# A change to a kernel

A Trainium2 kernel in Tile. Each change is traced through the code before it is run; then its result is given, and at the end why.

## The kernel

This version passes the check below. Parts that the changes do not touch are left out, as marked.

~~~python
import math
from contextlib import ExitStack
import numpy as np
import concourse.bass as bass
import concourse.tile as tile
from concourse import mybir
from concourse.masks import make_identity
from concourse._compat import with_exitstack
F32 = mybir.dt.float32
AF = mybir.ActivationFunctionType
ALU = mybir.AluOpType
AX = mybir.AxisListType
PSUM = bass.MemoryType.PSUM
P = 128
EPS = 1e-5
NUM_HEADS = 16
HEAD_DIM = 32
N_GROUP = 4
TOPK_GROUP = 2
TOP_K = 2
# ... lines 21 to 57 left out
):
    nc = tc.nc
    B, S, D = x.shape
    NE, _, INTER = w_up.shape
    HID = shared_up.shape[1]
    NT = S // P
    NK = D // P
    NI = INTER // P
    NH = HID // P
    NGRP = NUM_HEADS // 4
    SCALE = 1.0 / math.sqrt(HEAD_DIM)
    GSZ = NE // N_GROUP
    HALF = S // 2
    T = B * S
    I32, U32 = mybir.dt.int32, mybir.dt.uint32
    const = ctx.enter_context(tc.tile_pool(name="const", bufs=1))
    small = ctx.enter_context(tc.tile_pool(name="small", bufs=4))
    sh = ctx.enter_context(tc.tile_pool(name="sh", bufs=1))
    ps_s = ctx.enter_context(tc.tile_pool(name="ps_s", bufs=2, space=PSUM))
    ps_o = ctx.enter_context(tc.tile_pool(name="ps_o", bufs=4, space=PSUM))
    dram = ctx.enter_context(tc.tile_pool(name="dram", bufs=1, space=bass.MemoryType.DRAM))
    sb = ctx.enter_context(tc.tile_pool(name="sb", bufs=1))
    until_routed = ExitStack()
    at = until_routed.enter_context(tc.tile_pool(name="at", bufs=1))
    REGION = T + P
    NTILES = (TOP_K * T) // P + NE - 1
    W, NUMBER = D + 2 * NE, D + NE
    table = dram.tile([NE * REGION + P, W], F32, name="table")
    x_rows = dram.tile([T, D], F32, name="x_rows")
    sums = [dram.tile([T + P, D], F32, name=f"sums_{i}") for i in range(2)]
    def load_rows(src, b, name):
        t = sh.tile([P, NT, D], F32, tag="x", name=f"{name}_{b}")
        for i in range(NT):
            nc.sync.dma_start(t[:, i, :], src[b, i * P : (i + 1) * P, :])
        return t
    xs, res = {0: load_rows(x, 0, "x")}, {}
    none = sb.tile([P, W], F32, name="none")
    nc.vector.memset(none, 0.0)
    nc.gpsimd.iota(none[:, NUMBER : NUMBER + 1], pattern=[[0, 1]], base=T, channel_multiplier=1,
                   allow_small_or_imprecise_dtypes=True)
    numbers = sb.tile([P, B * NT], F32, name="numbers")
    nc.gpsimd.iota(numbers, pattern=[[P, B * NT]], base=0, channel_multiplier=1,
                   allow_small_or_imprecise_dtypes=True)
    experts_ = sb.tile([P, NE], F32, name="experts")
    nc.gpsimd.iota(experts_, pattern=[[1, NE]], base=0, channel_multiplier=0,
                   allow_small_or_imprecise_dtypes=True)
    ident = const.tile([P, P], F32, name="ident")
# ... lines 105 to 140 left out
    pe = at.tile([P, S], F32, name="pe")
# ... lines 142 to 144 left out
    wuq, buq = content_weights(w_uq, b_uq, "uq")
    for t in (wuq, buq, wqr, bqr):
        nc.vector.tensor_scalar(t, t, SCALE, None, ALU.mult)
    wuv = at.tile([P, D], F32, name="wuv")
    nc.sync.dma_start(wuv, w_uv)
    buv = at.tile([P, NK], F32, name="buv")
    with nc.allow_non_contiguous_dma(reason="a bias of 2 KB, once"):
        nc.sync.dma_start(buv, b_uv.rearrange("(m p) -> p m", p=P))
    wo = chunked(w_o, "wo", at)
    bo = on_all_partitions(b_o, "bo")
    wr = chunked(w_router_t, "wr", at)
    ebias = on_all_partitions(e_bias, "ebias")
    tri = const.tile([P, NE, NE], F32, name="tri")
    nc.vector.memset(tri, 0.0)
    for i in range(1, NE):
# ... lines 160 to 165 stand in the diff
    nc.vector.memset(ones, 1.0)
    nc.vector.memset(counts[0], 0.0)
    earlier = const.tile([P, P], F32, name="earlier")
    nc.gpsimd.memset(earlier, 1.0)
    nc.gpsimd.affine_select(
        out=earlier, in_=earlier, pattern=[[1, P]], compare_op=ALU.is_gt, fill=0.0,
        base=0, channel_multiplier=-1,
    )
    eR = const.tile([P, NE], F32, name="eR")
    nc.gpsimd.iota(eR, pattern=[[REGION, NE]], base=0, channel_multiplier=0,
                   allow_small_or_imprecise_dtypes=True)
    def norm_stats(rows, name, by_scalar=False):
        n = len(rows)
        mv = small.tile([P, n, 2], F32, tag="mv", name=f"mv_{name}")
        for i, r in enumerate(rows):
            st = small.tile([P, 6], F32, tag="st", name=f"st_{name}_{i}")
            nc.vector.bn_stats(st, r)
            nc.vector.bn_aggr(mv[:, i, :], st)
        rstd = small.tile([P, n], F32, tag="rstd", name=f"rstd_{name}")
        if by_scalar:
            nc.scalar.activation(rstd, mv[:, :, 1], AF.Sqrt, bias=eps_t)
            nc.vector.reciprocal(rstd, rstd)
            return shift(mv, rstd, name)
        var = small.tile([P, n], F32, tag="var", name=f"var_{name}")
        nc.vector.tensor_scalar(var, mv[:, :, 1], EPS, None, ALU.add)
        t = small.tile([P, n], F32, tag="newton", name=f"newton_{name}")
        nc.vector.tensor_scalar(
            t.bitcast(I32), var.bitcast(I32), 1, None, ALU.logical_shift_right
        )
        nc.vector.tensor_scalar(
            rstd.bitcast(I32), t.bitcast(I32), -1.0, float(0x5F3759DF), ALU.mult, ALU.add
        )
        nc.vector.tensor_scalar(var, var, -0.5, None, ALU.mult)
        for _ in range(3):
            nc.vector.tensor_tensor(t, rstd, rstd, ALU.mult)
            nc.vector.tensor_tensor(t, t, var, ALU.mult)
            nc.vector.scalar_tensor_tensor(rstd, t, 1.5, rstd, ALU.add, ALU.mult)
        return shift(mv, rstd, name)
    def shift(mv, rstd, name):
        off = small.tile(list(rstd.shape), F32, tag="off", name=f"off_{name}")
        nc.vector.scalar_tensor_tensor(off, mv[:, :, 0], -1.0, rstd, ALU.mult, ALU.mult)
        return rstd, off
    def normalize(dst, src, rstd, off, i):
        nc.scalar.activation(
            dst, src, AF.Identity, bias=off[:, i : i + 1], scale=rstd[:, i : i + 1]
        )
    def turn_rows(rows, dstT, i, name):
        pt = ps_o.tile([P, NK, P], F32, tag="o", name=f"pt_{name}_{i}")
        for k in range(NK):
            nc.tensor.transpose(pt[:, k, :], rows[:, i, k * P : (k + 1) * P], ident)
        nc.scalar.copy(dstT[:, :, i * P : (i + 1) * P], pt)
    xnT, lat, vs, kq = {}, {}, {}, {}
    def norm_x(b):
        rstd, off = norm_stats([xs[b][:, i, :] for i in range(NT)], f"a{b}")
        for i in range(NT):
# ... lines 221 to 227 stand in the diff
    def project(b, what):
        w, bias = {"ckv": (wdkv, bdkv), "cq": (wdq, bdq)}[what]
        ps = ps_o.tile([P, S], F32, tag="o", name=f"ps_{what}_{b}")
        for k in range(NK):
            nc.tensor.matmul(
                ps, lhsT=w[:, k, :], rhs=xnT[b][:, k, :], start=(k == 0), stop=(k == NK - 1)
            )
        t = at.tile([P, S], F32, tag=what, name=f"{what}_{b}")
        nc.scalar.activation(t, ps, AF.Identity, bias=bias)
        lat[b, what] = t
    def project_rope(b):
        ps = ps_o.tile([P, S], F32, tag="o", name=f"ps_rope_{b}")
        for k in range(NK):
            for s, w in enumerate((wkr, wkr, wqr, wqr)):
                nc.tensor.matmul(
                    ps[s * HEAD_DIM : (s + 1) * HEAD_DIM, :],
                    lhsT=w[:, k, :],
                    rhs=xnT[b][:, k, :],
                    start=(k == 0),
                    stop=(k == NK - 1),
                )
        half = P // 2
        for i, (what, bias) in enumerate((("kr", bkr), ("qr", bqr))):
# ... lines 251 to 254 left out
    def rope_scores(b, a):
        tiles = []
        for qt in (2 * a, 2 * a + 1):
            ps = ps_o.tile([P, S], F32, tag="o", name=f"ps_rope_{b}_{qt}")
            r0 = qt % 2 * HEAD_DIM
# ... lines 260 to 267 left out
        for qt, ps in zip((2 * a, 2 * a + 1), tiles):
            rope[b, qt] = at.tile([P, S], F32, tag="rope", name=f"rope_{b}_{qt}", bufs=NT)
            nc.scalar.copy(rope[b, qt], ps)
    def values(b, i):
        if i == 0:
            vs[b] = at.tile([P, NT, D], F32, tag="v", name=f"v_{b}")
        ps = ps_o.tile([P, D], F32, tag="o", name=f"ps_v_{b}_{i}")
        nc.tensor.matmul(
            ps, lhsT=lat[b, "ckv"][:, i * P : (i + 1) * P], rhs=wuv, start=True, stop=True
        )
        nc.scalar.copy(vs[b][:, i, :], ps)
    def heads(b, m):
        got = []
        for w, bias, c, tag in (
            (wuk, buk, lat[b, "ckv"], "k"),
            (wuq, buq, lat[b, "cq"], "q"),
        ):
            ps = ps_o.tile([P, S], F32, tag="o", name=f"ps_{tag}_{b}_{m}")
# ... lines 286 to 291 left out
    rope, probs, pTs, ctxs = {}, {}, {}, {}
    def scores(b, g):
        m, qt = divmod(g, NT)
        k, q = kq[b, m]
        tiles = []
        for h in range(4):
            if h % 2 == 0:
                tiles.append(ps_s.tile([P, 2, S], F32, tag="s", name=f"s_{b}_{g}_{h // 2}"))
            r0 = h * HEAD_DIM
# ... lines 301 to 307 left out
        pr = at.tile([P, 4, S], F32, tag="p", name=f"p_{b}_{g}", bufs=2)
        nmax = small.tile([P, 4], F32, tag="nmax", name=f"nmax_{b}_{g}")
        den = small.tile([P, 4], F32, tag="den", name=f"den_{b}_{g}")
        for h in range(4):
            nc.vector.tensor_tensor_reduce(
# ... lines 313 to 315 left out
                scale=-1.0,
# ... lines 317 to 321 left out
            nc.scalar.activation(
# ... lines 323 to 325 left out
                bias=nmax[:, h : h + 1],
                scale=-1.0,
# ... lines 328 to 330 left out
    def keys_first(b, g, a):
        m, qt = divmod(g, NT)
        if qt == 0 and a == 0:
            pTs[b, m] = at.tile([P, 4, NT, S], F32, tag="pT", name=f"pT_{b}_{m}")
        pr, _ = probs[b, g]
        for h in (2 * a, 2 * a + 1):
            pt = ps_o.tile([P, NT, P], F32, tag="o", name=f"pt_{b}_{g}_{h}")
            for c in range(NT):
                nc.tensor.transpose(pt[:, c, :], pr[:, h, c * P : (c + 1) * P], ident)
            to = pTs[b, m][:, h, :, qt * P : (qt + 1) * P]
            if h % 2 == 0:
                nc.vector.tensor_copy(to, pt)
            else:
                nc.scalar.copy(to, pt)
        if a == 1:
            del probs[b, g]
    def divide(b, g):
        pr, den = probs[b, g]
        rden = small.tile([P, 4], F32, tag="rden", name=f"rden_{b}_{g}")
        nc.vector.reciprocal(rden, den)
        for h in range(4):
            nc.gpsimd.tensor_scalar(
                pr[:, h, :], pr[:, h, :], rden[:, h : h + 1], 1.0, ALU.mult, ALU.mult
            )
    def weighted_sum(b, m):
        ps = ps_o.tile([P, S], F32, tag="o", name=f"o_{b}_{m}")
        pT = pTs.pop((b, m))
        for c in range(NT):
            for h in range(4):
                r0 = h * HEAD_DIM
                col = (4 * m + h) * HEAD_DIM
                nc.tensor.matmul(
                    ps[r0 : r0 + HEAD_DIM, :],
                    lhsT=vs[b][:, c, col : col + HEAD_DIM],
                    rhs=pT[:, h, c, :],
                    start=(c == 0),
                    stop=(c == NT - 1),
                )
        ctxs[b, m] = at.tile([P, S], F32, tag="ctx", name=f"ctx_{b}_{m}", bufs=5)
        nc.scalar.activation(ctxs[b, m], ps, AF.Identity, bias=buv[:, m : m + 1])
    ao, xT, sc_, chosen_ = {}, {}, {}, {}
    def project_out(b, i):
        if i == 0:
            ao[b] = at.tile([P, NT, W], F32, tag="ao", name=f"ao_{b}")
# ... lines 375 to 387 stand in the diff
        rstd, off = norm_stats(rows, f"o{b}")
        for i, r in enumerate(rows):
            normalize(r, r, rstd, off, i)
            xb = res[b][:, i, :]
            nc.gpsimd.tensor_tensor(xb, xb, r, ALU.add)
            r0 = b * S + i * P
            nc.sync.dma_start(x_rows[r0 : r0 + P, :], xb)
    def norm_f(b):
        rstd, off = norm_stats([res[b][:, i, :] for i in range(NT)], f"f{b}")
        for i in range(NT):
            normalize(ao[b][:, i, 0:D], res[b][:, i, :], rstd, off, i)
# ... lines 399 to 406 stand in the diff
        this = values.unsqueeze(3).to_broadcast(shape)
        gt = sb.tile(shape, F32, tag=f"gt{n}", name=f"gt_{name}")
        nc.vector.tensor_tensor(gt, other, this, ALU.is_gt)
        eq = sb.tile(shape, F32, tag=f"eq{n}", name=f"eq_{name}")
        nc.vector.tensor_tensor(eq, other, this, ALU.is_equal)
        before = tri[:, 0:n, 0:n].unsqueeze(1).to_broadcast(shape)
        nc.vector.tensor_tensor(eq, eq, before, ALU.mult)
        nc.vector.tensor_tensor(gt, gt, eq, ALU.add)
        chosen = sb.tile([P, per, n], F32, tag=f"chosen{n}", name=f"chosen_{name}", bufs=2)
# ... lines 416 to 435 stand in the diff
    def groups(b):
        sc = sc_[b]
        s = sb.tile([P, NT, NE], F32, tag="sm", name=f"s_{b}")
        nc.vector.tensor_tensor(s, sc, ebias.unsqueeze(1).to_broadcast([P, NT, NE]), ALU.add)
        assert GSZ == 4
        sg = s.rearrange("p t (g e) -> p (t g) e", e=GSZ)
        two = sb.tile([P, NT * N_GROUP, 6], F32, tag="two", name=f"two_{b}")
        nc.vector.tensor_tensor(two[:, :, 0:3], sg[:, :, 0:3], sg[:, :, 1:4], ALU.add)
        nc.vector.tensor_tensor(two[:, :, 3:5], sg[:, :, 0:2], sg[:, :, 2:4], ALU.add)
        nc.vector.tensor_tensor(two[:, :, 5:6], sg[:, :, 0:1], sg[:, :, 3:4], ALU.add)
        gs = sb.tile([P, NT, N_GROUP], F32, tag="gs", name=f"gs_{b}")
        nc.vector.tensor_reduce(gs.rearrange("p t g -> p (t g)"), two, AX.X, ALU.max)
        gm = top(gs, N_GROUP, TOPK_GROUP, NT, f"g_{b}")
        gmb = gm.rearrange("p t g -> p (t g)").unsqueeze(2).to_broadcast([P, NT * N_GROUP, GSZ])
        nc.vector.tensor_tensor(sg, sg, gmb, ALU.mult)
        nc.vector.tensor_scalar(sg, sg, 0.0, None, ALU.add)
        chosen_[b] = (s, sb.tile([P, NT, NE], F32, tag="chosen", name=f"chosen_{b}"))
    def experts(b):
        s, chosen = chosen_[b]
        best = sb.tile([P, NT, 8], F32, tag="best", name=f"best_{b}")
        where = sb.tile([P, NT, 8], U32, tag="where", name=f"where_{b}")
        for i in range(NT):
            nc.vector.max(best[:, i, :], s[:, i, :])
            nc.vector.max_index(where[:, i, :], best[:, i, :], s[:, i, :])
        nth = sb.tile([P, NT, TOP_K], F32, tag="nth", name=f"nth_{b}")
        nc.vector.tensor_copy(nth, where[:, :, 0:TOP_K])
        shape = [P, NT, NE]
        second = sb.tile(shape, F32, tag="mine", name=f"second_{b}")
        for j, t in enumerate((chosen, second)):
            nc.vector.tensor_tensor(
                t, experts_.unsqueeze(1).to_broadcast(shape),
                nth[:, :, j : j + 1].to_broadcast(shape), ALU.is_equal,
            )
        nc.vector.tensor_tensor(chosen, chosen, second, ALU.add)
    def weights(b):
        chosen = chosen_[b][1]
        comb = ao[b][:, :, D:NUMBER]
        nc.vector.tensor_tensor(comb, chosen, sc_[b], ALU.mult)
        total = sb.tile([P, NT], F32, tag="total", name=f"total_{b}")
        nc.vector.tensor_reduce(total, comb, AX.X, ALU.add)
        nc.vector.tensor_scalar(total, total, 1e-20, None, ALU.add)
        nc.vector.reciprocal(total, total)
        nc.vector.tensor_tensor(
            comb, comb, total.unsqueeze(2).to_broadcast([P, NT, NE]), ALU.mult
        )
        nc.vector.memset(ao[b][:, :, NUMBER + 1 :], 0.0)
        nc.vector.tensor_copy(
            ao[b][:, :, NUMBER : NUMBER + 1], numbers[:, b * NT : (b + 1) * NT].unsqueeze(2)
        )
    def assign(b):
        chosen = chosen_[b][1]
        cum = sb.tile([P, NT + 1, NE], F32, tag="cum", name=f"cum_{b}")
        nc.vector.memset(cum[:, 0, :], 0.0)
        for i in range(NT):
            nc.vector.tensor_tensor(cum[:, i + 1, :], cum[:, i, :], chosen[:, i, :], ALU.add)
        ps = ps_o.tile([P, S], F32, tag="o", name=f"ps_pos_{b}")
        pos = ps[:, 0 : (NT + 1) * NE].rearrange("p (t e) -> p t e", e=NE)
        nc.tensor.matmul(pos, lhsT=ones, rhs=cum, start=True, stop=False)
        nc.tensor.matmul(pos[:, 0:NT, :], lhsT=earlier, rhs=chosen, start=False, stop=True)
# ... lines 495 to 500 stand in the diff
        )
        mine = sb.tile([P, NT, NE], F32, tag="mine", name=f"mine_{b}")
        nc.vector.tensor_tensor(mine, slot, chosen, ALU.mult)
        pl = sb.tile([P, NT, TOP_K], F32, tag="place", name=f"place_{b}")
        total = sb.tile([P, NT], F32, tag="stotal", name=f"stotal_{b}")
        nc.vector.tensor_reduce(total, mine, AX.X, ALU.add)
        nc.vector.tensor_reduce(pl[:, :, 1], mine, AX.X, ALU.max)
        nc.vector.tensor_tensor(pl[:, :, 0], total, pl[:, :, 1], ALU.subtract)
        nc.vector.tensor_copy(slots[b], pl)
    def unordered(put):
        tc.declare_no_dep(put.ins, group="scatter", reason="the scatters write different rows")
        tc.add_to_no_dep_group("scatter", put.ins)
    def scatter(idx, src):
        unordered(
            nc.gpsimd.indirect_dma_start(
                out=table[:, :],
                out_offset=bass.IndirectOffsetOnAxis(ap=idx, axis=0),
# ... lines 518 to 526 left out
    def send(b, i):
        for j in range(TOP_K):
            scatter(slots[b][:, i, j : j + 1], ao[b][:, i, :])
    hT, wsu_, ysum = {}, {}, {}
    def load_wsu(b, a, i):
        if (b, a, i) not in wsu_ and 2 * b + a < 2 * B - LATE:
            wsu = sh.tile([P, NK, INTER], F32, tag="wsu", name=f"wsu_{b}_{a}_{i}", bufs=2)
# ... lines 534 to 536 left out
    def shared_up_chunk(b, a, i, late):
# ... lines 538 to 544 left out
        if i == 0:
            hT[b] = sh.tile([P, NH, HALF], F32, tag="hT", name=f"hT_{b}_{a}")
        if late:
            ps = ps_s.tile([P, 2, S], F32, tag="s", name=f"h_{b}_{a}_{i}")[:, 0, :]
        else:
            ps = ps_o.tile([P, S], F32, tag="o", name=f"h_{b}_{a}_{i}")
# ... lines 551 to 560 left out
    def shared_down_tile(b, a, t, half, finish):
# ... lines 562 to 564 left out
        for i in range(half * NH // 2, (half + 1) * NH // 2):
            nc.tensor.matmul(
                ysum[c],
                lhsT=hT[b][:, i, t * P : (t + 1) * P],
                rhs=wsd[:, i, :],
                start=(i == 0),
                stop=(i == NH - 1),
            )
        if half == 1:
            finish(ysum.pop(c), c)
    def store_shared(ps, c):
        y = sh.tile([P, D], F32, tag="ysh", name=f"ysh_{c}", bufs=2)
        nc.scalar.copy(y, ps)
        nc.sync.dma_start(sums[0][c * P : (c + 1) * P, :], y)
    UP, DOWN = 1.72, 3.43
    def shared_list(k, finish, late=False):
        b, a = divmod(k, 2)
        got = [(UP, lambda i=i: shared_up_chunk(b, a, i, late)) for i in range(NH)]
        got += [
            (DOWN, lambda t=t, i=i: shared_down_tile(b, a, t, i, finish))
            for t in range(NT // 2)
# ... lines 586 to 615 stand in the diff
        first = sb.tile([P, NE], F32, tag="sm", name="first")
# ... lines 617 to 645 stand in the diff
        xg, xgT, hg, share, to = {}, {}, {}, {}, {}
        sets = []
        for i in range(NBUF):
            sets.append((
                rt.tile([P, NK, INTER], F32, name=f"set_up_{i}"),
                rt.tile([P, NI, D], F32, name=f"set_down_{i}"),
            ))
        def fetch_rows(j):
            row = nc.sync.value_load(lists[0:1, 0, j : j + 1], min_val=0, max_val=NE * REGION)
            xg[j] = rt.tile([P, W], F32, tag="xg", name=f"xg_{j}", bufs=4)
            nc.sync.dma_start(xg[j], table[bass.ds(row, P), :])
        def fetch_weights(j):
            e = nc.sync.value_load(lists[0:1, 1, j : j + 1], min_val=0, max_val=NE - 1)
            load = nc.sync.value_load(lists[0:1, 2, j : j + 1], min_val=0, max_val=1)
            wu, wd = sets[j % NBUF]
            nc.sync.dma_start(
                wu, w_up[bass.ds(e, 1)].rearrange("o (c p) i -> p (o c) i", p=P), cond=load
            )
            nc.sync.dma_start(
                wd, w_down[bass.ds(e, 1)].rearrange("o (c p) d -> p (o c) d", p=P), cond=load
# ... lines 666 to 695 left out
        def down(j):
# ... lines 697 to 707 left out
            nc.gpsimd.indirect_dma_start(
                out=sums[j % 2][:, :],
                out_offset=bass.IndirectOffsetOnAxis(ap=to[j], axis=0),
# ... lines 711 to 715 left out
        for j in range(NBUF - 1):
            fetch_weights(j)
        for j in range(AHEAD):
            fetch_rows(j)
        turn(0)
        for j in range(NTILES + 1):
            if j + 1 < NTILES:
                turn(j + 1)
            if j < NTILES:
                up(j)
            if j > 0:
                down(j - 1)
            if j + AHEAD < NTILES:
                fetch_rows(j + AHEAD)
            if j + NBUF - 1 < NTILES:
# ... lines 731 to 764 stand in the diff
        now, e, n = [], b - 1, b + 1
        add = lambda cost, f, *args: now.append((cost, lambda: f(*args)))
        if e >= 0:
            if g in (2, 3):
                for i in (2 * g - 4, 2 * g - 3):
                    add(4 * MM, project_out, e, i)
            if g == 4:
                add(0, residual, e)
            if g == 5:
                add(0, norm_f, e)
            if g == 6:
# ... lines 776 to 782 stand in the diff
            if g == 9:
                add(0, weights, e)
            if g == 10:
                add(0.5, assign, e)
            if g in (11, 12):
                for i in (2 * g - 22, 2 * g - 21):
                    add(0, send, e, i)
        if b < B:
            m, r = divmod(g, NT)
            if g == 0:
                add(MM, rope_scores, b, 1)
            if g == 1:
                for i in range(NT):
                    add(MM, values, b, i)
            if r == 2 and m + 1 < NGRP:
                add(2 * MM, heads, b, m + 1)
        if n < B:
            if g == 6:
                now.append((0, lambda: xs.__setitem__(n, load_rows(x, n, "x"))))
# ... lines 802 to 806 left out
            if g == 11:
                add(4 * MM, project, n, "cq")
            if g == 12:
                add(4 * MM, project, n, "ckv")
            if g == 13:
                add(4 * MM, project_rope, n)
            if g == 14:
                add(2 * MM, heads, n, 0)
            if g == 15:
                add(MM, rope_scores, n, 0)
        return now
    with tc.manual_schedule(engines={mybir.EngineType.PE}):
        norm_x(0)
        for i in range(NT):
            turn_x(0, i)
        for what in ("ckv", "cq"):
            project(0, what)
# ... lines 824 to 878 stand in the diff
    wsu_all = late.tile([P, NK, HID], F32, name="wsu_all")
    until_tail = ExitStack()
    rt = until_tail.enter_context(tc.tile_pool(name="rt", bufs=1))
# ... lines 882 to 888 stand in the diff
    until_tail.close()
    end = ctx.enter_context(tc.tile_pool(name="end", bufs=1))
    with tc.manual_schedule(engines={mybir.EngineType.PE, mybir.EngineType.SP}):
        n = 0
        for f, c in [(None, None)] * LEAD + items:
            if f is not None:
                f()
            if (f is None or c is not None) and n < len(order):
                if order[n] not in x_:
                    load_x(order[n])
                load_sums(order[n])
                n += 1
        for f in puts:
            f()
# ... lines 903 to 911 left out
def kernel(**inputs):
# ... lines 913 to 916 left out
    def give(name, a):
        arrays[name] = np.ascontiguousarray(a)
        args.append(
            nc.dram_tensor(name, a.shape, mybir.dt.from_np(a.dtype), kind="ExternalInput").ap()
# ... lines 921 to 924 left out
    shape = tuple(inputs["L0_attn_x"].shape)
    give("pe_dram", rope_table(shape[1], HEAD_DIM))
    args.append(nc.dram_tensor("out_0_dram", shape, F32, kind="ExternalOutput").ap())
# ... lines 928 to 931 left out
~~~

## The check

Each version is built for the chip and then run in the instruction-level simulator with its race detector on. The run must end, and the outputs must be finite and agree with the reference within bounds. A version can fail by a data race, a semaphore race, a deadlock, NaN or inf, wrong values, a read of memory that it has not written, or a refusal by the build. The simulator fills memory that was never written with NaN and refuses most reads of bytes that still belong to an earlier tile. Tile gives a tile its slot at its first write; tiles of one tag take their slots in the order in which the code first writes them, while other ready work may be reordered; a deadlock over slots is found when the kernel is built. The race detector takes semaphore waits and drains, with what follows from them, as order. Queue order serves between TensorE's matmuls and transposes, except in the row-tile case below; on another engine it does not order a compute instruction's write after an earlier compute instruction's read, whatever the distance. It also counts as data races, when nothing orders them, two engines on one PSUM bank and 32-partition quadrant, reads included; two matmuls from different row tiles of one tiling mode into one bank and quadrant; and two Pool instructions in which different Q7 cores both read or both write the same 16 partitions, the cores being counted from each operand's start partition. A wait on an engine's compute instruction covers its earlier compute instructions. Most reads of SBUF or PSUM bytes last written under another tensor's name are refused, padding included.

## Change 1, to the kernel above

~~~diff
--- before.py
+++ after.py
@@ -160,6 +160,7 @@
         nc.vector.memset(tri[:, i, 0:i], 1.0)
     wsd = chunked(shared_down, "wsd", const)
     nc.sync.dma_start(table[NE * REGION :, :], none)
+    pad_rows = const.tile([P, NE], I32, name="pad_rows")
     slots = [const.tile([P, NT, TOP_K], I32, name=f"slots_{b}") for b in range(B)]
     counts = [const.tile([P, NE], F32, name=f"counts_{i}") for i in range(B + 1)]
     ones = const.tile([P, P], F32, name="ones")
@@ -221,7 +222,7 @@
             normalize(xs[b][:, i, :], xs[b][:, i, :], rstd, off, i)
     def turn_x(b, i):
         if i == 0:
-            xnT[b] = sh.tile([P, NK, S], F32, tag="xT", name=f"xnT_{b}", bufs=3)
+            xnT[b] = sh.tile([P, NK, S], F32, tag="xnT", name=f"xnT_{b}")
         turn_rows(xs[b], xnT[b], i, f"a{b}")
         if i == NT - 1:
             del xs[b]
@@ -375,13 +376,7 @@
             res[b] = load_rows(x, b, "res")
         ps = ps_o.tile([P, D], F32, tag="o", name=f"ps_ao_{b}_{i}")
         for c in range(NK):
-            nc.tensor.matmul(
-                ps,
-                lhsT=ctxs[b, c][:, i * P : (i + 1) * P],
-                rhs=wo[:, c, :],
-                start=(c == 0),
-                stop=(c == NK - 1),
-            )
+            out_of_group(ps, b, c, i)
         nc.vector.tensor_tensor(ao[b][:, i, 0:D], ps, bo, ALU.add)
     def residual(b):
         rows = [ao[b][:, i, 0:D] for i in range(NT)]
@@ -399,8 +394,58 @@
         del res[b]
     def turn_f(b, i):
         if i == 0:
-            xT[b] = sh.tile([P, NK, S], F32, tag="xT", name=f"xT_{b}", bufs=3)
+            xT[b] = sh.tile([P, NK, S], F32, tag="xT", name=f"xT_{b}", bufs=2)
         turn_rows(ao[b], xT[b], i, f"f{b}")
+    def last_sequence(prev, fill):
+        b = B - 1
+        fill(0)
+        ao[b] = at.tile([P, NT, W], F32, tag="ao", name=f"ao_{b}")
+        xT[b] = sh.tile([P, NK, S], F32, tag="xT", name=f"xT_{b}", bufs=2)
+        acc = []
+        for a in range(NT // 2):
+            acc.append(ps_s.tile([P, 2, S], F32, tag="s", name=f"ps_acc_{a}"))
+            for i in (2 * a, 2 * a + 1):
+                nc.tensor.matmul(
+                    acc[a][:, i % 2, :], lhsT=ones[0:1, :], rhs=bo[0:1, :], start=True, stop=False
+                )
+                for c in range(NK - 1):
+                    out_of_group(acc[a][:, i % 2, :], b, c, i)
+            keys_first(*prev, a)
+        weighted_sum(b, NGRP - 1)
+        for i in range(NT):
+            out_of_group(acc[i // 2][:, i % 2, :], b, NK - 1, i)
+        norms = []
+        for i in range(NT):
+            ps, row, xb = acc[i // 2][:, i % 2, :], ao[b][:, i, 0:D], res[b][:, i, :]
+            normalize(row, ps, *norm_stats([ps], f"o{b}_{i}", True), 0)
+            nc.vector.tensor_tensor(xb, xb, row, ALU.add)
+            r0 = b * S + i * P
+            nc.sync.dma_start(x_rows[r0 : r0 + P, :], xb)
+            normalize(row, xb, *norm_stats([xb], f"f{b}_{i}", True), 0)
+        fill(3.4)
+        for i in range(NT):
+            turn_rows(ao[b], xT[b], i, f"f{b}")
+            if i > 0:
+                logits(b, i - 1)
+            if i < NT - 1:
+                fill(1.7)
+        logits(b, NT - 1)
+        sigmoid(b)
+        groups(b)
+        experts(b)
+        fill(5.1)
+        assign(b)
+        weights(b)
+        for i in range(NT):
+            send(b, i)
+    def out_of_group(ps, b, c, i):
+        nc.tensor.matmul(
+            ps,
+            lhsT=ctxs[b, c][:, i * P : (i + 1) * P],
+            rhs=wo[:, c, :],
+            start=(c == 0 and b < B - 1),
+            stop=(c == NK - 1),
+        )
     def top(values, n, k, per, name):
         shape = [P, per, n, n]
         other = values.unsqueeze(2).to_broadcast(shape)
@@ -416,20 +461,21 @@
         nc.vector.tensor_reduce(chosen, gt, AX.X, ALU.add)
         nc.vector.tensor_scalar(chosen, chosen, float(k), None, ALU.is_lt)
         return chosen
-    def logits(b):
-        ps = ps_o.tile([P, S], F32, tag="o", name=f"ps_r_{b}")
-        pr = ps[:, 0 : NT * NE].rearrange("p (t e) -> p t e", e=NE)
-        for i in range(NT):
-            for k in range(NK):
-                nc.tensor.matmul(
-                    pr[:, i, :],
-                    lhsT=xT[b][:, k, i * P : (i + 1) * P],
-                    rhs=wr[:, k, :],
-                    start=(k == 0),
-                    stop=(k == NK - 1),
-                )
+    def logits(b, i):
+        if i == 0:
+            ps = ps_o.tile([P, S], F32, tag="o", name=f"ps_r_{b}")
+            sc_[b] = ps[:, 0 : NT * NE].rearrange("p (t e) -> p t e", e=NE)
+        for k in range(NK):
+            nc.tensor.matmul(
+                sc_[b][:, i, :],
+                lhsT=xT[b][:, k, i * P : (i + 1) * P],
+                rhs=wr[:, k, :],
+                start=(k == 0),
+                stop=(k == NK - 1),
+            )
+    def sigmoid(b):
         sc = sb.tile([P, NT, NE], F32, tag="sc", name=f"sc_{b}")
-        nc.scalar.activation(sc, pr, AF.Exp, scale=-1.0)
+        nc.scalar.activation(sc, sc_[b], AF.Exp, scale=-1.0)
         nc.vector.tensor_scalar(sc, sc, 1.0, None, ALU.add)
         nc.vector.reciprocal(sc, sc)
         sc_[b] = sc
@@ -495,6 +541,8 @@
         nc.vector.tensor_tensor(counts[b + 1], pos[:, NT, :], counts[b], ALU.add)
         base = sb.tile([P, NE], F32, tag="base", name=f"base_{b}")
         nc.vector.tensor_tensor(base, counts[b], eR, ALU.add)
+        if b == B - 2:
+            nc.vector.tensor_tensor(pad_rows, counts[b + 1], eR, ALU.add)
         slot = sb.tile([P, NT, NE], F32, tag="slot", name=f"slot_{b}")
         nc.vector.tensor_tensor(
             slot, pos[:, 0:NT, :], base.unsqueeze(1).to_broadcast([P, NT, NE]), ALU.add
@@ -586,30 +634,21 @@
             for i in range(2)
         ]
         return got
+    def pads(e):
+        rows = S + P
+        row = nc.sync.value_load(pad_rows[0:1, e : e + 1], min_val=0, max_val=NE * REGION - rows)
+        nc.sync.dma_start(
+            table[bass.ds(row, rows), :].rearrange("(i p) w -> p i w", p=P),
+            none.unsqueeze(1).to_broadcast([P, rows // P, W]),
+        )
     def plan():
         n = counts[B]
-        NQ = T // P
-        steps = sb.tile([P, NTILES + 1], F32, tag="gs", name="steps")
-        nc.gpsimd.iota(steps, pattern=[[1, NTILES + 1]], base=0, channel_multiplier=0,
-                       allow_small_or_imprecise_dtypes=True)
-        pads = sb.tile([P, NE], I32, tag="base", name="pads")
-        nc.vector.tensor_tensor(pads, n, eR, ALU.add)
-        for e in range(NE):
-            queue = nc.sync if e % 2 else nc.scalar
-            row = queue.value_load(pads[0:1, e : e + 1], min_val=0, max_val=NE * REGION - P)
-            unordered(queue.dma_start(table[bass.ds(row, P), :], none))
-        full = sb.tile([P, NE], F32, tag="stotal", name="full")
-        nc.vector.tensor_scalar(full, n, 1.0 / P, None, ALU.mult)
-        big = sb.tile([P, NE, NQ], F32, tag="gt16", name="big")
-        nc.vector.tensor_tensor(
-            big,
-            full.unsqueeze(2).to_broadcast([P, NE, NQ]),
-            steps[:, 0:NQ].unsqueeze(1).to_broadcast([P, NE, NQ]),
-            ALU.is_gt,
-        )
+        t = sb.tile([P, NE], I32, tag="base", name="tiles_i")
+        nc.vector.tensor_scalar(t, n, float(P - 1), None, ALU.add)
+        nc.vector.tensor_scalar(t, t, P.bit_length() - 1, None, ALU.logical_shift_right)
         tiles = sb.tile([P, NE], F32, tag="sc", name="tiles")
-        nc.vector.tensor_reduce(tiles, big, AX.X, ALU.add)
-        ends = sb.tile([P, NE, NE], F32, tag="eq16", name="ends")
+        nc.vector.tensor_copy(tiles, t)
+        ends = sb.tile([P, NE, NE], F32, tag="slot", name="ends")
         nc.vector.tensor_tensor(
             ends, tri[:, 0:NE, 0:NE], tiles.unsqueeze(1).to_broadcast([P, NE, NE]), ALU.mult
         )
@@ -617,29 +656,37 @@
         nc.vector.tensor_reduce(first, ends, AX.X, ALU.add)
         last = sb.tile([P, NE], F32, tag="chosen", name="last")
         nc.vector.tensor_tensor(last, first, tiles, ALU.add)
-        shape = [P, NTILES, NE]
-        at = steps[:, 0:NTILES].unsqueeze(2).to_broadcast(shape)
-        cmp = sh.tile(shape, F32, tag="hT", name="cmp")
-        expert = sb.tile([P, NTILES], F32, tag="cum", name="expert")
-        nc.vector.tensor_tensor(cmp, at, last.unsqueeze(1).to_broadcast(shape), ALU.is_ge)
-        nc.vector.tensor_reduce(expert, cmp, AX.X, ALU.add)
-        begun = sb.tile([P, NTILES], F32, tag="slot", name="begun")
-        nc.vector.tensor_tensor(cmp, at, first.unsqueeze(1).to_broadcast(shape), ALU.is_ge)
-        nc.vector.tensor_tensor(cmp, cmp, first.unsqueeze(1).to_broadcast(shape), ALU.mult)
-        nc.vector.tensor_reduce(begun, cmp, AX.X, ALU.max)
-        row = sb.tile([P, NTILES], F32, tag="mine", name="row")
-        nc.vector.tensor_tensor(row, steps[:, 0:NTILES], begun, ALU.subtract)
-        used = sb.tile([P, NTILES], F32, tag="two", name="used")
-        nc.vector.tensor_scalar(used, expert, float(NE), float(P), ALU.is_lt, ALU.mult)
-        nc.vector.tensor_tensor(row, row, used, ALU.mult)
-        nc.vector.tensor_scalar(used, expert, float(REGION), None, ALU.mult)
+        got = sb.tile([P, 2], F32, tag="stotal", name="got")
+        cmp = sb.tile([P, NE], F32, tag="mine", name="cmp")
+        this = numbers[:, 0:1]
+        nc.vector.tensor_scalar(cmp, last, this, None, ALU.is_le)
+        nc.vector.tensor_reduce(got[:, 0:1], cmp, AX.X, ALU.add)
+        nc.vector.scalar_tensor_tensor(cmp, first, this, first, ALU.is_le, ALU.mult)
+        nc.vector.tensor_reduce(got[:, 1:2], cmp, AX.X, ALU.max)
+        nc.vector.tensor_tensor(got[:, 1:2], this, got[:, 1:2], ALU.subtract)
+        spread = sb.tile([P, 2, P], F32, tag="spread", name="spread")
+        for i in range(2):
+            nc.vector.tensor_scalar(spread[:, i, :], ident, got[:, i : i + 1], None, ALU.mult)
+        ps = ps_o.tile([P, S], F32, tag="o", name="ps_plan")[:, 0 : 2 * P]
+        nc.tensor.matmul(
+            ps, lhsT=ones, rhs=spread.rearrange("p i j -> p (i j)"), start=True, stop=True
+        )
+        expert = sb.tile([P, NTILES], F32, tag="expert", name="expert")
+        nc.vector.tensor_copy(expert, ps[:, 0:NTILES])
         lists = sb.tile([P, 3, NTILES], I32, tag="lists", name="lists")
+        nc.vector.tensor_scalar(lists[:, 1, :], expert, float(NE - 1), None, ALU.min)
         nc.vector.memset(lists[:, 2, 0:NBUF], 1)
         nc.vector.tensor_tensor(
             lists[:, 2, NBUF:], expert[:, NBUF:], expert[:, : NTILES - NBUF], ALU.not_equal
         )
-        nc.vector.tensor_tensor(lists[:, 0, :], row, used, ALU.add)
-        nc.vector.tensor_scalar(lists[:, 1, :], expert, float(NE - 1), None, ALU.min)
+        row = sb.tile([P, NTILES], F32, tag="row", name="row")
+        nc.vector.scalar_tensor_tensor(
+            row, expert, float(NE), ps[:, P : P + NTILES], ALU.is_lt, ALU.mult
+        )
+        nc.vector.tensor_scalar(row, row, float(P), None, ALU.mult)
+        nc.vector.scalar_tensor_tensor(
+            lists[:, 0, :], expert, float(REGION), row, ALU.mult, ALU.add
+        )
         return lists, expert
     NBUF = 3
     def routed(rt, lists, expert, beside):
@@ -731,34 +778,40 @@
                 fetch_weights(j + NBUF - 1)
             if j % 2 == 1 and beside:
                 beside.pop(0)()
-    XTILES = 24
-    SLOTS, LEAD = 11, 9
+    XPAIRS = 14
+    SLOTS, LEAD = 5, 4
+    def rows_of(t, c):
+        return t[c * P : (c + 2) * P, :].rearrange("(t p) d -> p t d", p=P)
     def load_x(c):
-        x_[c] = late.tile([P, D], F32, tag="xe", name=f"xe_{c}", bufs=XTILES)
-        nc.sync.dma_start(x_[c], x_rows[c * P : (c + 1) * P, :])
+        x_[c] = late.tile([P, 2, D], F32, tag="xe", name=f"xe_{c}", bufs=XPAIRS)
+        nc.sync.dma_start(x_[c], rows_of(x_rows, c))
     def load_sums(c):
-        acc_[c] = end.tile([P, 2, D], F32, tag="end", name=f"end_{c}", bufs=SLOTS)
+        acc_[c] = end.tile([P, 2, 2, D], F32, tag="end", name=f"end_{c}", bufs=SLOTS)
         for i in range(2):
-            nc.sync.dma_start(acc_[c][:, i, :], sums[i][c * P : (c + 1) * P, :])
-    def complete(c, shared=None):
-        t, xe = acc_.pop(c), x_.pop(c)
-        acc = t[:, 0, :]
-        nc.vector.tensor_tensor(acc, acc, t[:, 1, :], ALU.add)
+            nc.sync.dma_start(acc_[c][:, i], rows_of(sums[i], c))
+    def complete(c, tiles=(0, 1), shared=None):
+        acc, xe = acc_[c][:, 0], x_[c]
+        k = slice(tiles[0], tiles[-1] + 1)
+        nc.vector.tensor_tensor(acc[:, k], acc[:, k], acc_[c][:, 1, k], ALU.add)
         if shared is not None:
-            nc.vector.tensor_tensor(acc, acc, shared, ALU.add)
-        rstd, off = norm_stats([acc], f"y{c}", True)
-        nc.scalar.activation(acc, acc, AF.Identity, bias=off, scale=rstd)
-        b, i = divmod(c, NT)
+            nc.vector.tensor_tensor(acc[:, tiles[0]], acc[:, tiles[0]], shared, ALU.add)
+        rstd, off = norm_stats([acc[:, t] for t in tiles], f"y{c}_{tiles[0]}", True)
+        for i, t in enumerate(tiles):
+            normalize(acc[:, t], acc[:, t], rstd, off, i)
         def put():
-            nc.gpsimd.tensor_tensor(xe, xe, acc, ALU.add)
-            nc.gpsimd.dma_start(out[b, i * P : (i + 1) * P, :], xe)
+            last = c >= B * NT - 2
+            (nc.vector if last else nc.gpsimd).tensor_tensor(xe[:, k], xe[:, k], acc[:, k], ALU.add)
+            b, i = divmod(c, NT)
+            rows = out[b, (i + tiles[0]) * P : (i + tiles[-1] + 1) * P, :]
+            (nc.sync if last else nc.gpsimd).dma_start(
+                rows.rearrange("(t p) d -> p t d", p=P), xe[:, k]
+            )
         for f in puts:
             f()
         puts[:] = [put]
     puts = []
     LATE = 3
-    BUDGET = 5.0
-    BRIDGE = {4: 14.0, 8: 8.0, 9: 6.0}
+    BUDGET = 5.4
     MM = 0.858
     waiting = []
     def beside(b, g):
@@ -776,7 +829,9 @@
                 for i in range(NT):
                     add(0.44, turn_f, e, i)
             if g == 7:
-                add(3.5, logits, e)
+                for i in range(NT):
+                    add(0.9, logits, e, i)
+                add(0, sigmoid, e)
                 add(0, groups, e)
             if g == 8:
                 add(0, experts, e)
@@ -824,55 +879,65 @@
         project_rope(0)
         heads(0, 0)
         rope_scores(0, 0)
+        def fill(room):
+            while waiting and (room > 0 or waiting[0][2] < 2 * B - 4):
+                cost, f, _ = waiting.pop(0)
+                f()
+                room -= cost
         prev, room = None, 0.0
-        for b in range(B + 1):
+        for b in range(B):
             for g in range(NSTEP):
-                if b == B and g > 12:
-                    continue
-                if b < B:
-                    scores(b, g)
+                scores(b, g)
                 now = beside(b, g)
                 spent = sum(cost for cost, _ in now)
                 at_hand = (b, g // NT - 1) if g >= NT else (b - 1, NGRP - 1)
-                if g % NT == 1 and at_hand in pTs:
+                sum_up = g % NT == 1 and at_hand in pTs
+                spent += 4 * MM * sum_up
+                room = min(max(room, -1.0), 1.7) + BUDGET - spent
+                more = []
+                while waiting and (room > 0 or g == 5 and waiting[0][2] < 2 * b - 4):
+                    more.append(waiting.pop(0)[0:2])
+                    room -= more[-1][0]
+                if sum_up:
+                    before, now, more = (more if g == 1 else now + more), (now if g == 1 else []), []
+                    for cost, f in before:
+                        f()
                     weighted_sum(*at_hand)
-                    spent += 4 * MM
                 if prev is not None:
                     keys_first(*prev, 0)
-                if b < B:
-                    divide(b, g)
-                room = max(room, -1.0) + (BUDGET if b < B else BRIDGE.get(g, 0)) - spent
-                while waiting and room > 0:
-                    now.append(waiting.pop(0))
-                    room -= now[-1][0]
-                for cost, f in now:
+                divide(b, g)
+                for cost, f in now + more:
                     f()
                 if prev is not None:
                     keys_first(*prev, 1)
-                prev = (b, g) if b < B else None
+                prev = b, g
                 if g == 7 and b > 0:
                     for k in (2 * b - 2, 2 * b - 1):
                         if k < 2 * B - LATE:
-                            waiting += shared_list(k, store_shared)
+                            waiting += [(*w, k) for w in shared_list(k, store_shared)]
                 if b == 0:
                     clear(g)
-        for cost, f in waiting:
-            f()
+                if b == B - 1 and g == 11:
+                    res[b] = load_rows(x, b, "res")
+                if b == B - 1 and g >= 12:
+                    for e in range(4 * g - 48, 4 * g - 44):
+                        pads(e)
+            print("left", b, round(sum(w[0] for w in waiting)), end=" ")
+        last_sequence(prev, fill)
+        lists, expert = plan()
+        fill(1e9)
     until_routed.close()
-    lists, expert = plan()
-    early, items, ups, downs = iter(range((2 * B - LATE) * NT // 2)), [], 0, 0
+    early, items = iter(range(0, (2 * B - LATE) * 2, 2)), []
     for k in range(2 * B - LATE, 2 * B):
-        last = iter(range(k * NT // 2, (k + 1) * NT // 2))
-        for cost, f in shared_list(k, lambda ps, c: complete(c, ps), True):
-            ups += cost == UP
-            downs += cost == DOWN
-            done = cost == DOWN and downs % 2 == 0
-            items.append((f, next(last) if done else None))
-            if done or cost == UP and ups % 2 == 0:
+        def one(ps, c):
+            complete(c - c % 2, (c % 2,), ps)
+        for n, (cost, f) in enumerate(shared_list(k, one, True)):
+            items.append((f, 2 * k if n == NH + 3 else None))
+            if len(items) > 6 and n % 2 == 1:
                 c = next(early, None)
                 if c is not None:
                     items.append((lambda c=c: complete(c), c))
-    items += [(lambda c=c: complete(c), c) for c in early]
+    assert next(early, None) is None
     order = [c for _, c in items if c is not None]
     x_, acc_ = {}, {}
     late = ctx.enter_context(tc.tile_pool(name="late", bufs=1))
@@ -882,7 +947,7 @@
     with tc.manual_schedule(engines={mybir.EngineType.PE, mybir.EngineType.SP}):
         fetch = [
             lambda: nc.sync.dma_start(wsu_all, shared_up.rearrange("(c p) n -> p c n", p=P))
-        ] + [lambda c=c: load_x(c) for c in order[:XTILES]]
+        ] + [lambda c=c: load_x(c) for c in order[:XPAIRS]]
         routed(rt, lists, expert, fetch)
         for f in fetch:
             f()
~~~

### Trace

1. The hunks in order.
 - `pad_rows` [P, NE] I32 joins const.
 - `xnT` leaves tag "xT" (3 slots) for its own tag with one slot. "xT" keeps 2.
 - `project_out` calls `out_of_group`. A new `last_sequence` accumulates in two `ps_s` tiles.
 - `logits` takes `(b, i)` and `sigmoid` is split off.
 - `assign` fills `pad_rows` for b = B-2.
 - `pads(e)` writes S+P rows per expert. `plan` is rewritten around a matmul.
 - The tail works on pairs: XPAIRS 14, SLOTS 5, LEAD 4.
 - The main loop drops its b == B pass, adds `fill`, and tags waiting items with k.
 - `items` is rebuilt.

2. Sizes. `ps_s.tile([P, 2, S])` twice beside four "o" tiles fills eight banks when S = 512, so NT = 4. D = 512 makes NK = 4. The tag `gt16` shows NE = 16. DOWN = 3.43 is four MM, so NH = 8. B is not printed. 8 fits: XTILES was 24 of 32 tiles, and NTILES = 64+15 = 79.

3. Can the single xnT slot block? `xnT[n]` is first written at a step after g = 6. The readers of `xnT[b]` are `project` and `project_rope`, at g = 11..13 of the previous b. `heads` reads `lat`. PE therefore reaches the new write after the old reads.

4. Can two xT slots block PE in its manual order? `xT[b-1]` is first written at g = 6 and needs the slot of `xT[b-3]`, read by k = 2b-6 and 2b-5. At g = 5 the line `g == 5 and waiting[0][2] < 2 * b - 4` drains k up to 2b-5. For b = 3 that is k = 0, 1. In `last_sequence`, `fill(0)` drains k < 2B-4, up to 2B-5, which is `xT[B-3]`. The late lists k = 13, 14, 15 need `xT[6]` and `xT[7]`, exactly the two kept.

5. Order at g % 4 == 1. At g = 1, `now` holds `values(b, i)`, whose tag "v" has one slot still read by `weighted_sum(b-1, 3)`. The tuple keeps `now` after the sum for g == 1. At g = 5, 9, 13 `now + more` runs first, and none of the printed items there writes vs. The pT slot is rewritten by `keys_first(prev, 0)`, after `weighted_sum` in both cases.

6. `last_sequence` accumulation. For i = 0: the K = 1 matmul of `ones[0:1]` by `bo[0:1]` starts the bank, then c = 0..2 follow with start False because `c == 0 and b < B - 1` is false for b = 7. c = 3 comes after `weighted_sum` and stops. Each i owns one bank (`acc[i // 2][:, i % 2, :]` is 2 KiB), so no other `first_mm` clears it. Transposes from `keys_first` go to "o" banks. Both kinds of matmul start at row 0, and their tilings differ (K = 1 against K = 128), so the rule on row tiles of one mode is not met.
 Are both "s" slots free? `scores(7, 15)` is consumed by vector and scalar work that needs nothing later from PE.

7. Does the last step still do all its work? `divide(7, 15)` ran in the loop and `keys_first(7, 15, a)` runs here, followed by `weighted_sum(7, 3)`. `res[7]` is loaded at g = 11 into tag "x", free since `norm_f(6)` at g = 5. No `xs[8]` exists. `ao[7]` is first written by `normalize(row, ps, ...)` after the sends of 6. VectorE and ScalarE take each PSUM bank as one tensor's accesses, which get semaphores. The bias is inside the sum, so the norm sees the same values as before.

8. PSUM slots with `logits` split. `ps_r_7` stays live from i = 0 to `sigmoid`. A half-done `ysum` may hold another. Transposes and up chunks share the other two, each released by an evacuation. The start of group i = 1 clears the bank's bits, but group 0 is complete and its data stays, as the Trainium skill's PSUM page says only bits are cleared.

9. `pads`. The row is e·REGION + counts[7], at most 15·REGION + T - S. `max_val` is 16·REGION - S - P, the same number since REGION = T + P. The write ends at e·REGION + T + P at most, inside the region. Loops: g = 12 gives e = 0..3 and g = 15 gives 12..15. `pad_rows` was written by `assign(6)` at g = 10.
 Could the padding erase rows? Batch 6 ends below counts[7]. Batch 7's sends are traced afterwards, and `pads` is not in the scatter group, so each side waits. Should only the first scatter carry that wait, the later ones sit behind it on the Pool queue. After batch 7, at least P padding rows remain beyond counts[8]. Pad numbers T+p repeat with period 128, so a gathered tile never names one twice.

10. `plan`. (n + 127) >> 7 on I32 is the ceiling. On partition p, `this` = p. `got[:, 0]` counts `last <= p`, and `got[:, 1]` is p minus the greatest `first <= p`. ones.T times the diagonal puts got[j] in column j on every partition, 79 ≤ 128 columns. For an unused tile expert = 16, so row = 0 and lists[0] = 16·REGION, the block filled from `none`. `scalar_tensor_tensor` takes one PSUM input, as a VectorE instruction may. All of `lists` is written: row 1 by min, row 2 in two parts, row 0 last. Tag "slot" grows to 1 KiB while gt16 and eq16 (3 KiB) go.

11. Tail items. Each late list has 12 items and odd n gives six chances. The first list uses n = 7, 9, 11 because len must exceed 6: 3 + 6 + 6 = 15 chances for 13 early pairs, so the assert holds. `complete` for t = 0 of pair 2k is at n = 9, before its order entry at n = 11. Four loads of lead cover the single early pair between.
 Slots: after completion j, 4 + j pairs are loaded and the next load makes 5 + j, less finished ones. The first trip has c0 (put pending) plus four, which is 5. The second has put0 issued and c1..c5. It fits, and put0 is on Pool, not behind SP.
 xe: order[14] is loaded after ten completions, with slots free. The final pair's store is on sync after all loads.

12. Shapes: `acc_[c][:, 1, k]` is [P, len, D], like `acc[:, k]`. `xe[:, k]` matches `rows.rearrange("(t p) d -> p t d")`. i is 0 or 2, so a pair stays in one b. The finish argument's definition is left out. It must be the tile number, since `store_shared` uses it as c·P.

13. Space. xe goes from 48 to 56 KiB while end falls from 44 to 40. Parts of the rt pool are left out, so the total cannot be formed. A rough count with INTER = 256 stays under 208 KiB. `eps_t` is also defined in left-out lines and was already read by the tail.

14. Weighing. No fault is found in the printed lines. The riskiest new access is `pads` against batch 7's scatters. It is closed by `pads` being outside the group and traced before `last_sequence`, with its bound exactly at the region's end. Left over are the unformed routed-phase space total and the slot order under manual PE, which steps 4 and 11 close. The forecast is a pass.

Verdict before the run: it passes the check (chance of passing: 77 in 100).

### Result

The version passed the check.

## Why change 1 passed

A near version deadlocked:

~~~text
DeadlockException: Deadlock detected!
Tile wsu_4_0_0_9121 (needed by I-9122, InstDMACopy from kernel.py::582) is waiting for a slot of tag 'wsu' of pool 'sh' (bufs=2); all of that tag's slots are held by wsu_3_1_4_8846, wsu_3_1_6_8862.
Tile xnT_7_8908 (needed by I-8914, InstTensorCopy from kernel.py::217) is waiting for a slot of tag 'xT' of pool 'sh' (bufs=3); all of that tag's slots are held by xT_3_5881, xT_4_7248, xT_5_8605.
Tile cum_7_11180 (needed by I-11181, InstMemset from kernel.py::533) is waiting for a slot of tag 'cum' of pool 'sb' (bufs=1); all of that tag's slots are held by cum_6_10314.
[cut]
~~~

From that version to this one (the hunks that bear on the fault; 3 others are left out):

~~~diff
--- before.py
+++ after.py
@@ -223,5 +223,5 @@
     def turn_x(b, i):
         if i == 0:
-            xnT[b] = sh.tile([P, NK, S], F32, tag="xT", name=f"xnT_{b}", bufs=3)
+            xnT[b] = sh.tile([P, NK, S], F32, tag="xnT", name=f"xnT_{b}")
         turn_rows(xs[b], xnT[b], i, f"a{b}")
         if i == NT - 1:
@@ -395,10 +395,11 @@
     def turn_f(b, i):
         if i == 0:
-            xT[b] = sh.tile([P, NK, S], F32, tag="xT", name=f"xT_{b}", bufs=3)
+            xT[b] = sh.tile([P, NK, S], F32, tag="xT", name=f"xT_{b}", bufs=2)
         turn_rows(ao[b], xT[b], i, f"f{b}")
     def last_sequence(prev, fill):
         b = B - 1
+        fill(0)
         ao[b] = at.tile([P, NT, W], F32, tag="ao", name=f"ao_{b}")
-        xT[b] = sh.tile([P, NK, S], F32, tag="xT", name=f"xT_{b}", bufs=3)
+        xT[b] = sh.tile([P, NK, S], F32, tag="xT", name=f"xT_{b}", bufs=2)
         acc = []
         for a in range(NT // 2):
@@ -804,5 +812,5 @@
     puts = []
     LATE = 3
-    BUDGET = 5.0
+    BUDGET = 5.4
     MM = 0.858
     waiting = []
@@ -873,6 +881,6 @@
         rope_scores(0, 0)
         def fill(room):
-            while waiting and room > 0:
-                cost, f = waiting.pop(0)
+            while waiting and (room > 0 or waiting[0][2] < 2 * B - 4):
+                cost, f, _ = waiting.pop(0)
                 f()
                 room -= cost
@@ -888,6 +896,6 @@
                 room = min(max(room, -1.0), 1.7) + BUDGET - spent
                 more = []
-                while waiting and room > 0:
-                    more.append(waiting.pop(0))
+                while waiting and (room > 0 or g == 5 and waiting[0][2] < 2 * b - 4):
+                    more.append(waiting.pop(0)[0:2])
                     room -= more[-1][0]
                 if sum_up:
@@ -907,5 +915,5 @@
                     for k in (2 * b - 2, 2 * b - 1):
                         if k < 2 * B - LATE:
-                            waiting += shared_list(k, store_shared)
+                            waiting += [(*w, k) for w in shared_list(k, store_shared)]
                 if b == 0:
                     clear(g)
~~~

The easiest place to break is the xT ring, because PE keeps the code's order. The near version gave `xnT` and `xT` one tag with `bufs=3`. Its loop drained `waiting` only while `room > 0`.

The message shows the result. `xnT_7_8908` waits, and `xT_3_5881`, `xT_4_7248` and `xT_5_8605` hold all three slots. The `wsu` slots are held by `wsu_3_1_4_8846` and `wsu_3_1_6_8862`, so list k = 7, which reads `xT[3]`, was unfinished. Likely its remaining matmuls stood behind work on PE that needs `xnT_7`. The `cum_7_11180` line is likely a consequence.

Here `tag="xnT"` takes the projections out of that ring. Each list item also carries its k, and at g = 5 the loop drains while `waiting[0][2] < 2 * b - 4`, whatever the room. At b = 6 that issues whatever is left of k = 6 and 7, the readers of `xT[3]`, before `turn_f` writes `xT[5]` at g = 6. Two slots then hold `xT[4]` and `xT[5]`. `fill(0)` with `< 2 * B - 4` does the same through k = 11 before `xT[7]`. The larger `BUDGET` only shortens the backlog. The slot rule comes from the task's statement of Tile and from the message.

On a chip. No chip run of this version is shown, and a pass in the simulator leaves that open.

The trace in hindsight. The forecast was right. Step 4 decided it, with step 3 for xnT, though step 14 ranked the `pads` access as riskier. Step 11 is false in "order[14] is loaded after ten completions": four loads lead and completion j loads order[j + 3], so order[14] follows the eleventh. The conclusion on slots stands. The pass settles the open space total and the build's slot order for this version. Step 3 rested partly on the left-out `turn_x` calls, step 12 on the left-out `finish` argument, and step 13 on an assumed INTER.

To carry over. When deferred work reads tiles of a rotating tag and an engine keeps manual order, check that the last deferred reader of the slot's old tile is issued before the new tile's first write, by a condition on the tile index and not by a cost budget alone.
